# A change to a kernel

A Trainium2 kernel in raw Bass. Each change is traced through the code before it is run; then its result is given, and at the end why.

## The inputs

The reference program's inputs, by name, type and shape:

~~~text
L0_attn_hidden_states: float32 [4, 256, 512]
L0_attn_Wq: float32 [4096, 512]
L0_attn_Wk: float32 [1024, 512]
L0_attn_Wv: float32 [1024, 512]
L0_attn_Wo: float32 [512, 4096]
L0_attn_Wg: float32 [4096, 512]
L0_attn_Win: float32 [32, 512]
L0_attn_dt_bias: float32 [32]
L0_attn_A_log_bias: float32 [32]
L0_attn_gnorm_w: float32 [128]
L0_ffn_w_gate: float32 [1376, 512]
L0_ffn_w_up: float32 [1376, 512]
L0_ffn_w_down: float32 [512, 1376]
L0_c: float32 [4, 512]
L0_wmod: float32 [512, 3072]
~~~

## The kernel

This version passes the check below. Parts that the changes do not touch are left out, as marked.

~~~python
import math
from contextlib import ExitStack
import concourse.bass as bass
from concourse import mybir
ALU = mybir.AluOpType
ACT = mybir.ActivationFunctionType
F32 = mybir.dt.float32
F32R = mybir.dt.float32r
P = 128
B, L, HID = 4, 256, 512
H, KVH, D = 32, 8, 128
CHUNK = 128
INTER = 1376
EPS = 1e-5
GRP = H // KVH
KT = HID // P
NT = B * L // P
CPB = L // CHUNK
IT = -(-INTER // P)
HALF = B * L // 2
assert CHUNK == P and D == P and CPB == 2 and HALF == 512 and GRP == 4 and NT == 8
C_ID, C_COST, C_SINT, C_COS, C_SIN, C_TRI, C_SEL, C_END = 0, 128, 384, 640, 896, 1152, 1280, 1288
LANE = 32
EXP_CAP = 1e18
# ... lines 25 to 31 stand in the diff
LAST_OF = {i: max(e for e, f in enumerate(FFN) if f[0] == i) for i in range(len(W_ORDER))}
EARLY_E = 3
POOL_W = 3
TILE = 4 * HID
LN_SETS = ((0, 2), (2, 2), (4, 2), (6, 1), (7, 1))
POOL_SETS = 2
D_FIRST = 3
HEAD_AT = {2: 0, 3: 1, 4: 2, 6: 3}
HEAD_LOAD_AT = {0: 0, 2: 1, 3: 2, 5: 3}
SERIES, INNER = (13, 11, 9, 7, 5, 3), 3
CHAIN_ABS = 3
CHAIN_SQUARE = CHAIN_ABS + 4
CHAIN_G = CHAIN_SQUARE + 1 + len(SERIES) + 4
CHAIN_DIFF = CHAIN_G + 1
CHAIN_END = CHAIN_DIFF + 2
GUARD_END = 4
SA, CA, GA, SB, CB, GB = range(6)
MODS = (SA, CA, GA, GB, SB, CB)
def split_hi(engine, hi, full):
    return engine.tensor_copy(hi, full)
def split_lo(engine, lo, full, hi):
    return engine.tensor_tensor(lo, full, hi.bitcast(F32), ALU.subtract)
def three_products(pe, out, w_hi, w_lo, x_hi, x_lo, first, last):
    pe.matmul(out, w_hi, x_hi, start=first, stop=False)
    pe.matmul(out, w_hi, x_lo, start=False, stop=False)
    return pe.matmul(out, w_lo, x_hi, start=False, stop=last)
def build(nc, x_in, cT_in, wmod_in, wq_in, wg_in, wkv_in, wo_in, win_in, rows_in, gnorm_in,
          wgu_in, wd_in, cst_in, out):
    modrow = nc.dram_tensor("modrow", (2, B * HID), F32, kind="Internal").ap()
    gT_dram = nc.dram_tensor("gT_dram", (H, B * L), F32, kind="Internal").ap()
    with ExitStack() as outer:
        place = {}
        def sb(name, shape, dt=F32, side=None):
            tensor = outer.enter_context(nc.sbuf_tensor(name, shape, dt, side=side))
            place[name] = nc.sbuf_top if side else nc.sbuf_base - 4 * math.prod(shape[1:])
            return tensor
        cst = sb("cst", [P, C_TRI])
        x1 = sb("x1", [P, NT, HID])
        hT_hi = sb("hT_hi", [P, KT, B * L], F32R, "right")
        hT_lo = sb("hT_lo", [P, KT, B * L], F32R, "right")
        tok = sb("tok", [P, NT, 2, H])
        modT = sb("modT", [P, 2, KT, B])
        gnorm = sb("gnorm", [P, 1])
        raw_pair = sb("raw_pair", [P, KT, 2 * P])
# ... lines 76 to 79 left out
class Norm:
# ... lines 81 to 121 left out
    def tensor_turn(self, pe, b):
        pe.wait_ge(self.xn_done, 2 * b + 2)
        for c in range(CPB):
            for k in range(KT):
                last = self.nc.tensor.transpose(self.ps[b][:, c, k * P:(k + 1) * P],
                                                self.x1[:, 2 * b + c, k * P:(k + 1) * P], self.ident)
        last.then_inc(self.turned, 1)
    def scalar_modulate(self, act, b):
        act.wait_ge(self.turned, b + 1)
        if b >= 2:
            act.wait_ge(self.lo_done[0], b - 1)
        for k in range(KT):
            last = self.nc.scalar.activation(
                self.hf[:, b % 2, k].rearrange("p (c i) -> p c i", c=CPB),
                self.ps[b][:, :, k * P:(k + 1) * P], ACT.Identity,
                bias=self.shift[:, k, b:b + 1], scale=self.scale[:, k, b:b + 1])
        last.then_inc(self.hf_done, 1)
    def vector_split_hi(self, dve, b):
        dve.wait_ge(self.hf_done, b + 1)
        split_hi(self.nc.vector, self.hT_hi[:, :, b * L:(b + 1) * L], self.hf[:, b % 2]).then_inc(self.hi_done, 1)
    def vector_split_lo(self, dve, b):
        hi, lo = self.hT_hi[:, :, b * L:(b + 1) * L], self.hT_lo[:, :, b * L:(b + 1) * L]
        dve.wait_ge(self.hi_done, b + 1)
        split_lo(self.nc.vector, lo, self.hf[:, b % 2], hi).then_inc(self.lo_done[0], 1)
    def pool_split_lo(self, pool, b):
        hi, lo = self.hT_hi[:, :, b * L:(b + 1) * L], self.hT_lo[:, :, b * L:(b + 1) * L]
        pool.wait_ge(self.hi_done, b + 1)
        split_lo(self.nc.gpsimd, lo, self.hf[:, b % 2], hi).then_inc(self.lo_done[1], 1)
def layer(nc, ctx, place, cst, x1, hT_hi, hT_lo, tok, modT, gnorm, ident, modrow, gT_dram,
          x_in, cT_in, wmod_in, wq_in, wg_in, wkv_in, wo_in, win_in, rows_in,
          gnorm_in, cst_in, wgu_in, wd_in, out, raw_pair):
    with ExitStack() as inner:
        def sb(name, shape, dt=F32, side=None):
            tensor = ctx.enter_context(nc.sbuf_tensor(name, shape, dt, side=side))
            place[name] = nc.sbuf_top if side else nc.sbuf_base - 4 * math.prod(shape[1:])
            return tensor
        def over(name, shape, dt, address):
            return nc.alloc_sbuf_tensor_at(name, shape, dt, offset=address)
        def sem(name):
            return ctx.enter_context(nc.semaphore(name))
        wq_hi, wq_lo = (sb(n, [P, GRP, KT, D], F32R) for n in ("wq_hi", "wq_lo"))
        wg_hi, wg_lo = (sb(n, [P, GRP, KT, D], F32R) for n in ("wg_hi", "wg_lo"))
        wo_hi, wo_lo = (sb(n, [P, GRP, HID], F32R, "right") for n in ("wo_hi", "wo_lo"))
        wkv_hi, wkv_lo = (sb(n, [P, KT, 2 * D], F32R, "right") for n in ("wkv_hi", "wkv_lo"))
        raw_q, raw_g = sb("raw_q", [P, KT, D]), sb("raw_g", [P, KT, D])
        raw_kv, raw_o = raw_pair, sb("raw_o", [P, GRP, HID])
        q_lo, q_hi = (sb(n, [P, GRP, HALF], F32R) for n in ("q_lo", "q_hi"))
        q_late = over("q_late", [P, GRP, HALF], F32, place["q_hi"])
        x_mid = over("x_mid", [P, GRP, HID], F32, place["q_lo"])
        sg = sb("sg", [P, 2, GRP, HALF])
        dec = sb("dec", [P, 2, GRP, CPB, CHUNK])
        kT_hi, kT_lo = (sb(n, [P, 2, CPB * CHUNK], F32R) for n in ("kT_hi", "kT_lo"))
        kT_late = over("kT_late", [P, 2, CPB * CHUNK], F32, place["kT_hi"])
        expg = sb("expg", [P, GRP, CHUNK])
        scal = sb("scal", [P, 2 * CPB, 2, GRP])
        kr = sb("kr", [P, CPB, D])
        v = sb("v", [P, 2, D])
        v_hi, v_lo = sb("v_hi", [P, 2, CPB, D], F32R), sb("v_lo", [P, 2, CPB, D], F32R)
        cross = sb("cross", [P, GRP, CHUNK])
        prob, z = sb("prob", [P, GRP, CHUNK]), sb("z", [P, GRP, CHUNK])
        sq_parts = sb("sq_parts", [P, HALF], F32R)
        sq_top, sq_sum = sb("sq_top", [P // 2, HALF]), sb("sq_sum", [P // 2, HALF])
        prob_hi, prob_lo = (sb(n, [P, GRP, CHUNK], F32R) for n in ("prob_hi", "prob_lo"))
        rms = sb("rms", [P, HALF])
        z_hi, z_lo = sb("z_hi", [P, GRP, CHUNK], F32R), sb("z_lo", [P, GRP, CHUNK], F32R)
        sig = sb("sig", [P, HALF])
        q_cos, q_sin = sb("q_cos", [P, HALF]), sb("q_sin", [P, HALF])
        k_cos, k_sin = (q_cos[:, i * CPB * D:(i + 1) * CPB * D].rearrange("p (c d) -> p c d", c=CPB)
                        for i in range(2))
        ones = sb("ones_r", [P, P], F32R)
        eps_col = sb("eps_col", [P, 1])
        future = sb("future", [P, CHUNK])
        pairs = [ctx.enter_context(nc.psum_tensor(n, [P, 2, HALF], F32)) for n in ("ps_q_gt", "ps_kv_x", "ps_s_y", "ps_ss_o")]
        ps_q, ps_g, ps_kv, ps_x, ps_s, ps_y, ps_ss, ps_o = (pair[:, i] for pair in pairs for i in range(2))
        in_sq_top = place["sq_top"]
        def small(name, shape):
            nonlocal in_sq_top
            at, in_sq_top = in_sq_top, in_sq_top + 4 * math.prod(shape[1:])
            return over(name, shape, F32, at)
        norm_rows = [small("stats", [P, NT, 6]), small("mv", [P, NT, 2]), small("var", [P, NT]),
                     small("rstd", [P, NT])]
        gate_mag, gate_T = (small(n, [P, 2, B, KT]) for n in ("gate_mag", "gate_T"))
        sel = small("sel", [P, C_END - C_SEL])
        mod_early = small("mod_early", [P, 2, KT, B])
        silu_c = cross[:, 3].rearrange("p (k m) -> p k m", k=KT)
        win, win_hi = (w[:].rearrange("p (k h) -> p k h", k=KT) for w in (q_cos, sq_parts))
        win_lo = prob_hi
        rows = cross[:, 1, 0:2 * H].rearrange("p (r h) -> p r h", r=2)
        rate = cross[:, 1, 2 * H:3 * H]
        cT, sig_c = (cross[:, 2, i * KT * B:(i + 1) * KT * B] for i in range(2))
        z1, za, zs, zs2, zq, gdec = (
            raw_o[:, i // 2, i % 2 * NT * H:(i % 2 + 1) * NT * H].rearrange("p (t h) -> p t h", h=H)
            for i in range(6))
        zT = gT = [prob[0:H].rearrange("p h i -> p (h i)"), rms[0:H]]
        tri = cross[:, 0]
        hf = dec[:].rearrange("p s h c i -> p s h (c i)")
        gate_rows = dec[0:B * KT, 1, 0].rearrange("p c i -> p (c i)")
        wmod = {SA: q_late, CA: sg[:, 1], SB: x1[:, 0:4], CB: x1[:, 4:8], GA: q_late, GB: sg[:, 1]}
        ps_rows = {SA: ps_q, CA: ps_g, SB: ps_kv, CB: ps_kv, GA: ps_q, GB: ps_g}
        mod_part = [part[:].rearrange("p h i -> p (h i)") for part in (z, expg)]
        ps_modT = ps_y[:, 0:6 * KT * B].rearrange("p (m k b) -> p m k b", m=6, k=KT)
        ps_z, ps_glast = (ps_o[:, i * NT * H:(i + 1) * NT * H].rearrange("p (t h) -> p t h", h=H)
                          for i in range(2))
        ps_zT = ps_gT = [ps_x, ps_ss]
        norm = Norm(ctx, nc, norm_rows, x1, hT_hi, hT_lo, mod_early[:, 0], mod_early[:, 1], ident,
                    [pairs[1], pairs[3], pairs[2], pairs[3]], hf)
        grow = raw_o
        x_again = [raw[:].rearrange("p k d -> p (k d)") for raw in (raw_q, raw_g)] \
            + [x_mid[:, i] for i in range(GRP)] + [sg[:, 0, i] for i in range(2)]
        v_late = over("v_late", [P, D], F32, place["sq_parts"])
        prob_late = over("prob_late", [P, GRP, CHUNK], F32, place["prob_hi"])
        sq_whole = over("sq_whole", [P, HALF], F32, place["sq_sum"])
        w_hi, w_lo = (over(n, [P, 2, KT, 2 * P], F32R, place[at])
                      for n, at in (("wgu_hi", "wq_hi"), ("wgu_lo", "wq_lo")))
        raw_w = [raw_pair, over("raw_gu", [P, KT, 2 * P], F32, place["sg"] + 2 * TILE)]
        hf2 = over("hf2", [P, 2, KT, L], F32, place["wg_hi"])
        xn2 = over("xn2", [P, 4, HID], F32, place["wg_lo"])
        prod = [raw[:].rearrange("p k d -> p (k d)") for raw in (raw_q, raw_g)]
        cells_of = {n: [place[n] + i * TILE for i in range(count)] for n, count in
                    (("sig", 1), ("q_cos", 1), ("q_sin", 1), ("wkv_lo", 2), ("wkv_hi", 2),
                     ("wo_lo", 4), ("wo_hi", 4), ("dec", 20))}
        qT_at, sg_at = ([place[n] + i * TILE for i in range(2 * GRP)] for n in ("q_lo", "sg"))
# ... lines 244 to 254 left out
        raw_d += [raw_w[i % 2][:, j:j + 2].rearrange("p k n -> p (k n)")
                  for i in (len(W_ORDER) - 2, len(W_ORDER) - 1) for j in (0, 2)]
# ... lines 257 to 268 left out
        cos_k = cst[:, C_COS:C_COS + L].rearrange("p (c d) -> p c d", c=CPB)
        sin_k = cst[:, C_SIN:C_SIN + L].rearrange("p (c d) -> p c d", c=CPB)
# ... lines 271 to 287 left out
        y_ready = sem("y_ready")
# ... lines 289 to 302 left out
        sg_done = sem("sg_done")
# ... lines 304 to 314 left out
        plo_done = sem("plo_done")
        prob_done = sem("prob_done")
        sq_done = sem("sq_done")
# ... lines 318 to 320 left out
        zz_done = sem("zz_done")
# ... lines 322 to 413 left out
        def scale_sum(engine, who, t):
            engine.tensor_tensor(x1[:, t], x1[:, t], grow[:, t // CPB], ALU.mult)\
# ... lines 416 to 423 left out
        def _(sp):
# ... lines 425 to 483 left out
            def step(g, t, project, next_batch, next_group):
                if t % 2 == 0 and next_batch:
# ... lines 486 to 496 left out
            def load_w(i):
                sp.dma_start(raw_w[i % 2][:], wgu_in[W_ORDER[i]]).then_inc(w_loaded[i % 2], 16)
# ... lines 499 to 528 left out
            for i in range(POOL_W + 2, len(W_ORDER)):
                sp.wait_ge(wlo_done[1], i - 1 - POOL_W)
                load_w(i)
            for j in range(2):
                sp.wait_ge(wlo_done[1], len(W_ORDER) - 1 + j - POOL_W)
# ... lines 534 to 542 left out
        def _(pe):
# ... lines 544 to 564 left out
            def kv_chunk(g, b, c):
                bn = (b + 1) % B
                cut = slice((bn * CPB + c) * P, (bn * CPB + c + 1) * P)
# ... lines 568 to 571 left out
                if c == CPB - 1:
                    last.then_inc(kv_ready, 1)
            def kv_batch(g, b):
# ... lines 575 to 578 left out
                for c in range(CPB):
                    kv_chunk(g, b, c)
            def k_turn(g, b):
                pe.wait_ge(kr_done, g * 4 + (b + 2))
                pe.wait_ge(v_done, g * 4 + (b + 2))
                for c in range(CPB):
# ... lines 585 to 602 left out
            def mod_turn(slot):
                pe.wait_ge(rows_copied, slot + 1)
                part = mod_part[slot % 2]
                for k in range(KT):
                    last = nc.tensor.matmul(ps_modT[:, slot, k], part[:, k * P:(k + 1) * P], sel[:, 0:B],
# ... lines 608 to 733 left out
            def step(g, t, project, next_batch, next_group):
# ... lines 735 to 742 left out
                if c == 1 and next_batch:
# ... lines 744 to 746 left out
                if c == 0 and next_batch:
# ... lines 748 to 771 left out
            def square_sum_whole(g, t):
                pe.wait_ge(sq_done, g * 8 + (t + 1))
# ... lines 774 to 787 left out
            def ffn_gate(e):
                i, it, half = FFN[e]
                who, count = (0, i + 1) if i < POOL_W else (1, i + 1 - POOL_W)
                pe.wait_ge(whi_done, i + 1)
                pe.wait_ge(wlo_done[who], count)
                if half == 0:
                    pe.wait_ge(lo2_done[0], POOL_SETS)
                    pe.wait_ge(hf2_done, 2)
                else:
                    pe.wait_ge(lo2_done[1], len(LN_SETS) - POOL_SETS)
                if e > 0:
                    pe.wait_ge(gate_used, e)
                ffn_product(ps_g, i % 2, half, 0).then_inc(gate_ready, 1)
            def ffn_up(e):
                i, it, half = FFN[e]
                if e > 0:
                    pe.wait_ge(prod_done, e)
                ffn_product(ps_q, i % 2, half, 1).then_inc(up_ready, 1)
# ... lines 806 to 817 left out
            groups(pe, step, lambda t: None)
            g = KVH - 1
            scores_late(g, 4)
            cross_scores_late(g, 4)
            pe.wait_ge(kv_split, KVH)
            pe.wait_ge(kT_done, g * 4 + 3)
            kv_chunk(g, 2, 0)
            kv_chunk(g, 2, 1)
            y_product(g, 4)
            pe.wait_ge(prob_done, g * 8 + 5)
            scores_late(g, 5)
            out_with_sum(g, 4)
            square_sum_whole(g, 4)
            pe.wait_ge(zz_done, g * 8 + 5)
            y_product(g, 5)
            ln_turn(0)
            square_sum_whole(g, 5)
            k_turn(g, 2)
            pe.wait_ge(prob_done, g * 8 + 6)
            scores_late(g, 6)
            cross_scores_late(g, 6)
            out_with_sum(g, 5)
            ln_turn(1)
            pe.wait_ge(prob_done, g * 8 + 7)
            scores_late(g, 7)
            pe.wait_ge(zz_done, g * 8 + 6)
            y_exact(g, 6)
            out_with_sum(g, 6)
            square_sum_whole(g, 6)
            pe.wait_ge(zz_done, g * 8 + 7)
            y_exact(g, 7)
            ffn_gate(0)
            ffn_up(0)
            square_sum_whole(g, 7)
            out_with_sum(g, 7)
            ffn_gate(1)
# ... lines 854 to 863 stand in the diff
            pe.wait_ge(alo_done, max(e for e, f in enumerate(FFN) if f[2] == 0) + 1)
            for k in range(IT):
                pe.wait_ge(dlo_done, k + 1)
                down_product(0, k)
                down_product(1, k)
            for t in range(2, NT):
                if t == NT // 2:
                    pe.wait_ge(alo_done, len(FFN))
                pe.wait_ge(res_scaled, t - 1)
                for k in range(IT):
                    down_product(t, k)
        @block.scalar
        def _(act):
            def swap(g, t, first=False):
                act.wait_ge(q_ready, g * 8 + (t + 5))
                if not first:
                    act.wait_ge(rope_done, g * 8 + (t + 4))
                nc.scalar.activation(q_sin[0:64], ps_q[64:128, :], ACT.Copy)
                nc.scalar.activation(q_sin[64:128], ps_q[0:64, :], ACT.Copy).then_inc(swap_done, 1)
            def exp_gate(g, t):
                act.wait_ge(g_ready, g * 8 + (t + 5))
                nc.scalar.activation(sig[:], ps_g, ACT.Exp, scale=-1.0).then_inc(esig_done, 1)
            def sigmoid(g, t):
                act.wait_ge(cap_done, g * 8 + (t + 5))
                nc.scalar.activation(sig[:], sig[:], ACT.Ln, bias=1.0).then_inc(lsig_done, 1)
                act.wait_ge(lsig_done, g * 8 + (t + 5))
                nc.scalar.activation(sig[:], sig[:], ACT.Exp, scale=-1.0).then_inc(sig_done, 1)
            def exp_g(g, b):
                par = (b + 1) % 2
                act.wait_ge(dec_loaded, g * 64 + 16 * (b + 2))
                if b >= 0:
                    act.wait_ge(cross_done, g * 4 + (b + 1))
                nc.scalar.activation(expg[:], dec[:, par, :, 1], ACT.Exp).then_inc(expg_done, 1)
            def decays(g, t):
                bn, c = t // 2 % B, t % 2
                if c == 0:
                    act.wait_ge(mask_done, g * 4 + (t // 2 + 1))
                    act.wait_ge(scal_done, g * 4 + (t // 2 + 1))
                for h in range(GRP):
                    cell = dec[:, bn % 2, h, c]
                    last = nc.scalar.activation(cell, cell, ACT.Exp,
                                                bias=scal[:, bn % 2 * CPB + c, 0, h:h + 1])
                last.then_inc(dec_done, 1)
            def copy_v(g, b):
                act.wait_ge(kv_ready, g * 4 + (b + 2))
                ps_v = ps_kv.rearrange("p (c d) -> p c d", c=CPB)[:, :, D:2 * D]
# ... lines 910 to 914 left out
            def copy_kT(g, b, kT=kT_hi):
                act.wait_ge(kt_ready, g * 4 + (b + 2))
                nc.scalar.activation(kT[:, (b + 1) % 2], ps_kv[:, 0:CPB * P], ACT.Copy)\
# ... lines 918 to 943 left out
            act.dma_start(sel[:], cst_in[:, C_SEL:C_END]).then_inc(sel_loaded, 16)
            act.dma_start(tri, cst_in[:, C_TRI:C_SEL]).then_inc(small_loaded, 16)
# ... lines 946 to 1011 left out
            def squares(g, t):
                act.wait_ge(y_ready, g * 8 + (t + 1))
                nc.scalar.activation(sq_sum[:], ps_y[0:64], ACT.Square)
                nc.scalar.activation(sq_top[:], ps_y[64:128], ACT.Square).then_inc(sq_done, 1)
            def inverse_rms(g, t):
                act.wait_ge(ss_ready, g * 8 + (t + 1))
                nc.scalar.activation(rms[:], ps_ss, ACT.Ln, bias=eps_col[:], scale=1.0 / D)\
# ... lines 1019 to 1033 left out
            def step(g, t, project, next_batch, next_group):
# ... lines 1035 to 1064 left out
            def copy_v_whole(g, b):
                act.wait_ge(kv_ready, g * 4 + (b + 2))
                act.wait_ge(ss_ready, g * 8 + 4)
                ps_v = ps_kv.rearrange("p (c d) -> p c d", c=CPB)[:, :, D:2 * D]
                nc.scalar.activation(v[:, (b + 1) % 2], ps_v[:, 0], ACT.Copy)
                nc.scalar.activation(v_late[:], ps_v[:, 1], ACT.Copy).then_inc(v_done, 1)
            def squares_whole(g, t):
                act.wait_ge(y_ready, g * 8 + (t + 1))
                act.wait_ge(ss_ready, g * 8 + t)
                nc.scalar.activation(sq_whole[:], ps_y, ACT.Square).then_inc(sq_done, 1)
            def split_w_hi(i):
                act.wait_ge(w_loaded[i % 2], 16 * (i // 2 + 1))
                if i >= 2:
                    act.wait_ge(up_ready, LAST_OF[i - 2] + 1)
                nc.scalar.activation(w_hi[:, i % 2], raw_w[i % 2][:], ACT.Copy).then_inc(whi_done, 1)
            def ln_rstd(s):
                first, count = LN_SETS[s]
                span = slice(first, first + count)
                act.wait_ge(var2_done, s + 1)
                nc.scalar.activation(var[:, span], var[:, span], ACT.Ln).then_inc(lnvar2_done, 1)
                act.wait_ge(lnvar2_done, s + 1)
                nc.scalar.activation(rstd[:, span], var[:, span], ACT.Exp, scale=-0.5).then_inc(rstd2_done, 1)
            def ln_modulate(s):
                first, count = LN_SETS[s]
                b = first // CPB
# ... lines 1090 to 1099 left out
            def ffn_exp(e):
                act.wait_ge(gate_ready, e + 1)
                if e >= 2:
                    act.wait_ge(alo_done, e - 1)
                nc.scalar.activation(prod[e % 2], ps_g, ACT.Exp, scale=-1.0).then_inc(fexp_done, 1)
            def ffn_sigmoid(e):
                act.wait_ge(fcap_done, e + 1)
                nc.scalar.activation(prod[e % 2], prod[e % 2], ACT.Ln, bias=1.0).then_inc(flog_done, 1)
                act.wait_ge(flog_done, e + 1)
                nc.scalar.activation(prod[e % 2], prod[e % 2], ACT.Exp, scale=-1.0).then_inc(fsig_done, 1)
            def ffn_silu(e):
                act.wait_ge(gate_ready, e + 1)
                act.wait_ge(alo_done, e - 1)
                nc.scalar.activation(prod[e % 2], ps_g, ACT.Silu).then_inc(gate_used, 1)
            def ffn_hi(e):
                i, it, half = FFN[e]
                act.wait_ge(prod_done, e + 1)
                nc.scalar.activation(a_hi[it, half][:], prod[e % 2], ACT.Copy).then_inc(ahi_done, 1)
# ... lines 1118 to 1122 left out
            groups(act, step, lambda t: None)
            g = KVH - 1
            split_w_hi(0)
            copy_v_whole(g, 2)
            decays(g, 5)
            squares_whole(g, 4)
            ln_rstd(0)
            split_w_hi(1)
            split_prob_hi(g, 5)
            inverse_rms(g, 4)
            exp_g(g, 2)
            squares_whole(g, 5)
            ln_modulate(0)
            copy_kT(g, 2, kT_late)
            act.wait_ge(o_ready, g * 8 + 5)
            split_z_hi(g, 4)
            ln_rstd(1)
            decays(g, 6)
            inverse_rms(g, 5)
            decays(g, 7)
            act.wait_ge(o_ready, g * 8 + 6)
            split_z_hi(g, 5)
            ln_modulate(1)
            squares_whole(g, 6)
            inverse_rms(g, 6)
            act.wait_ge(o_ready, g * 8 + 7)
            split_z_hi(g, 6)
            ffn_exp(0)
            squares_whole(g, 7)
            ffn_sigmoid(0)
            ln_rstd(2)
            split_w_hi(2)
            inverse_rms(g, 7)
            ffn_hi(0)
            act.wait_ge(o_ready, g * 8 + 8)
            split_z_hi(g, 7)
# ... lines 1159 to 1178 stand in the diff
                        split_d_hi(k)
            act.wait_ge(up_ready, len(FFN))
            for k in range(D_FIRST, IT):
                split_d_hi(k)
        @block.vector
        def _(dve):
            def split_head_lo_g(g, j):
                dve.wait_ge(wh_hi_done, g * 4 + (j + 1))
                split_lo(nc.vector, wg_lo[:, j], raw_g[:], wg_hi[:, j])
            def split_head_lo_q(g, j):
                split_lo(nc.vector, wq_lo[:, j], raw_q[:], wq_hi[:, j]).then_inc(wh_split, 1)
            def split_head_lo(g, j):
                split_head_lo_g(g, j)
                split_head_lo_q(g, j)
            def split_kv_lo(g):
                dve.wait_ge(kv_hi_done, g + 1)
                split_lo(nc.vector, wkv_lo[:], raw_kv[:], wkv_hi[:]).then_inc(kv_split, 1)
            def split_o_lo(g):
                dve.wait_ge(wo_hi_done, g + 1)
                split_lo(nc.vector, wo_lo[:, 0:2], raw_o[:, 0:2], wo_hi[:, 0:2]).then_inc(wo_split, 1)
            def copy_scalars(g, b, first=False):
                t0 = (b + 1) % B * CPB
                if first:
                    dve.wait_ge(chain, CHAIN_END)
                nc.vector.tensor_copy(scal[:, t0 % 4:t0 % 4 + CPB],
                                      tok[:, t0:t0 + CPB, :, group_slice(g, b, GRP)])\
                    .then_inc(scal_done, 1)
            def split_v_lo(g, b):
                bn = (b + 1) % B
                dve.wait_ge(v_done, g * 4 + (b + 2))
                ps_v = ps_kv.rearrange("p (c d) -> p c d", c=CPB)[:, :, D:2 * D]
                split_lo(nc.vector, v_lo[:, bn % 2], ps_v, v_hi[:, bn % 2]).then_inc(vlo_done, 1)
            def rotate_k(g, b, t=0, late=False):
                ps_k = ps_kv.rearrange("p (c d) -> p c d", c=CPB)
                dve.wait_ge(v_done, g * 4 + (b + 2))
                if b >= 0:
# ... lines 1215 to 1245 left out
            def split_k_lo(g, b):
                dve.wait_ge(kT_done, g * 4 + (b + 2))
                split_lo(nc.vector, kT_lo[:, (b + 1) % 2], ps_kv[:, 0:CPB * P], kT_hi[:, (b + 1) % 2])\
# ... lines 1249 to 1309 left out
            def first_mask():
# ... lines 1311 to 1313 left out
                nc.vector.tensor_tensor(cells, cells,
                                        future[:].unsqueeze(1).broadcast_to([P, GRP * CPB, CHUNK]),
# ... lines 1316 to 1387 left out
            split_q_lo(0, -3)
            rotate_q_cos(0, -2)
            rotate_q_add(0, -2)
            chunk_end()
            decay_bias()
            cap(0, -2)
            state_weight()
            copy_scalars(0, -1, True)
            split_q_lo(0, -2)
            gate(0, -2)
            rotate_q_cos(0, -1)
            first_mask()
            rotate_q_add(0, -1)
            late_modT(4, 0.0)
            late_modT(5, 1.0)
            cap(0, -1)
            split_q_lo(0, -1)
            dve.wait_ge(zeros_done, 32)
            def probabilities(g, t, prob=prob):
                tile = t % NT
                dve.wait_ge(s_ready, g * 8 + (t + 1))
                dve.wait_ge(dec_done, g * 8 + (t + 1))
                nc.vector.tensor_tensor(prob[:], ps_s.rearrange("p (h i) -> p h i", h=GRP),
                                        dec[:, tile // 2 % 2, :, tile % 2], ALU.mult).then_inc(prob_done, 1)
            def cross_probabilities(g, t):
                b = t // 2
                dve.wait_ge(x_ready, g * 4 + (b + 1))
                dve.wait_ge(expg_done, g * 4 + (b + 1))
                for h in range(GRP):
                    last = nc.vector.scalar_tensor_tensor(
                        cross[:, h], ps_x[:, h * P:(h + 1) * P], scal[:, t % 4, 1, h:h + 1],
                        expg[:, h], ALU.mult, ALU.mult)
                last.then_inc(cross_done, 1)
            def sum_squares(g, t):
                dve.wait_ge(sq_done, g * 8 + (t + 1))
                nc.vector.tensor_tensor(sq_sum[:], sq_sum[:], sq_top[:], ALU.add).then_inc(sqsum_done, 1)
            def gated_y(g, t):
                half = t // 4
                dve.wait_ge(zlo_done, g * 8 + (t + 1))
                dve.wait_ge(sg_done, g * 8 + (4 * half + 4))
                nc.vector.tensor_tensor(z[:], ps_y.rearrange("p (h i) -> p h i", h=GRP),
                                        sg[:, half, :, rows_of(t)], ALU.mult).then_inc(zz_done, 1)
            def split_squares_lo(g, t):
                dve.wait_ge(sqhi_done, g * 8 + (t + 1))
                split_lo(nc.vector, sq_parts[64:128], sq_sum[:], sq_parts[0:64]).then_inc(sqlo_done, 1)
            def split_prob_lo(g, t, tail=False):
                if tail:
                    dve.wait_ge(prob_done, g * 8 + (t + 1))
                    split_hi(nc.vector, prob_hi[:], prob[:]).then_inc(phi_done, 1)
                dve.wait_ge(phi_done, g * 8 + (t + 1))
                split_lo(nc.vector, prob_lo[:], prob[:], prob_hi[:]).then_inc(plo_done, 1)
            def normed_z(g, t):
                dve.wait_ge(zz_done, g * 8 + (t + 1))
                dve.wait_ge(rms_done, g * 8 + (t + 1))
                nc.vector.tensor_tensor(z[:], z[:], rms[:].rearrange("p (h i) -> p h i", h=GRP),
                                        ALU.mult).then_inc(z_done, 1)
            def split_z_lo(g, t):
                dve.wait_ge(zhi_done, g * 8 + (t + 2))
                split_lo(nc.vector, z_lo[:], z[:], z_hi[:]).then_inc(zlo_done, 1)
            def step(g, t, project, next_batch, next_group):
                b, c = t // 2, t % 2
                heads, keys = next_group and t in HEAD_AT, next_group and t == GRP + 1
                gate(g, t - 1)
# ... lines 1451 to 1464 stand in the diff
                split_squares_lo(g, t)
                if c == 1 and (next_group or b == 0):
                    split_k_lo(g, b)
                if next_group:
                    split_q_lo(g, t)
                add_out(g, t)
                if c == 0:
                    cap(g, t)
                if heads:
                    split_head_lo(g + 1, HEAD_AT[t])
                if c == 0:
                    copy_scalars(g, b)
                if t == 0:
                    split_o_lo(g)
                probabilities(g, t + 1)
                if c == 1:
                    cap(g, t)
                normed_z(g, t)
                split_prob_lo(g, t + 1)
                split_z_lo(g, t)
                if keys:
                    split_kv_lo(g + 1)
            def gate_y(g, t):
                dve.wait_ge(sq_done, g * 8 + (t + 1))
                dve.wait_ge(zlo_done, g * 8 + (t + 1))
                dve.wait_ge(sg_done, g * 8 + 8)
                nc.vector.tensor_tensor(z[:], ps_y.rearrange("p (h i) -> p h i", h=GRP),
                                        sg[:, 1, :, rows_of(t)], ALU.mult).then_inc(zz_done, 1)
            def ln_stats(t):
                if t < POOL_TILES:
                    dve.wait_ge(residual[0], t + 1)
                else:
                    dve.wait_ge(residual[1], t - POOL_TILES + 1)
                nc.vector.bn_stats(stats[:, t], x1[:, t]).then_inc(stats2_done, 1)
                dve.wait_ge(stats2_done, t + 1)
                nc.vector.bn_aggr(mv[:, t], stats[:, t]).then_inc(mv2_done, 1)
            def scale_out(g, t):
                dve.wait_ge(ga_loaded, 16)
                dve.wait_ge(o_ready, g * 8 + (t + 1))
                nc.vector.tensor_tensor(x1[:, t - 1], ps_o, grow[:, (t - 1) // CPB], ALU.mult)\
# ... lines 1505 to 1508 left out
            def ln_variance(s):
                first, count = LN_SETS[s]
                span = slice(first, first + count)
                dve.wait_ge(mv2_done, first + count)
                nc.vector.tensor_scalar(var[:, span], mv[:, span, 1], EPS, None, ALU.add).then_inc(var2_done, 1)
            def ln_normalise(s):
                first, count = LN_SETS[s]
                dve.wait_ge(rstd2_done, s + 1)
                if s >= 2:
                    dve.wait_ge(turned2, s - 1)
                for t in range(first, first + count):
                    nc.vector.tensor_scalar(xn2[:, t % 4], x1[:, t], mv[:, t, 0:1], rstd[:, t:t + 1],
                                            ALU.subtract, ALU.mult).then_inc(xn2_done, 1)
# ... lines 1522 to 1534 left out
            def split_w_lo(i):
                dve.wait_ge(whi_done, i + 1)
                split_lo(nc.vector, w_lo[:, i % 2], raw_w[i % 2][:], w_hi[:, i % 2]).then_inc(wlo_done[1], 1)
            def ffn_cap(e):
                dve.wait_ge(fexp_done, e + 1)
                nc.vector.tensor_scalar(prod[e % 2], prod[e % 2], EXP_CAP, None, ALU.min)\
                    .then_inc(fcap_done, 1)
            def ffn_gated(e):
                dve.wait_ge(fsig_done, e + 1)
                nc.vector.tensor_tensor(prod[e % 2], ps_g, prod[e % 2], ALU.mult).then_inc(gate_used, 1)
            def ffn_prod(e):
                dve.wait_ge(gate_used, e + 1)
                dve.wait_ge(up_ready, e + 1)
                nc.vector.tensor_tensor(prod[e % 2], ps_q, prod[e % 2], ALU.mult).then_inc(prod_done, 1)
            def ffn_lo(e):
                i, it, half = FFN[e]
                dve.wait_ge(ahi_done, e + 1)
                split_lo(nc.vector, a_lo[it, half][:], prod[e % 2], a_hi[it, half][:]).then_inc(alo_done, 1)
# ... lines 1553 to 1560 left out
            ln_stats(0)
            gate(g, 3)
            ln_stats(1)
            gate_y(g, 4)
            ln_variance(0)
# ... lines 1566 to 1570 left out
            ln_normalise(0)
            rotate_k(g, 2, 4, True)
            ln_stats(2)
            normed_z(g, 4)
            copy_scalars(g, 2)
            ln_stats(3)
            ln_hi(0)
            ln_variance(1)
            split_z_lo(g, 4)
            ln_normalise(1)
            gate_y(g, 5)
            dve.wait_ge(plo_done, g * 8 + 6)
            dve.wait_ge(y_ready, g * 8 + 6)
            probabilities(g, 6)
            normed_z(g, 5)
            scale_out(g, 5)
            split_z_lo(g, 5)
            probabilities(g, 7, prob_late)
            ln_hi(1)
            gate_y(g, 6)
            cross_probabilities(g, 6)
            scale_out(g, 6)
            dve_residual(5)
            ln_stats(4)
            normed_z(g, 6)
            ln_stats(5)
            ln_variance(2)
            split_z_lo(g, 6)
            ffn_cap(0)
            gate_y(g, 7)
            ffn_gated(0)
            ln_normalise(2)
            ffn_prod(0)
            normed_z(g, 7)
            ffn_lo(0)
            scale_out(g, 7)
            split_z_lo(g, 7)
            dve_residual(6)
            ffn_cap(1)
            ln_stats(6)
            ln_variance(3)
# ... lines 1612 to 1639 stand in the diff
                        split_d_lo(k)
            for k in range(D_FIRST, IT):
                split_d_lo(k)
            dve.wait_ge(gb_loaded, 16)
            for t in range(NT):
                dve.wait_ge(down_ready, t + 1)
                if t >= 2:
                    dve.wait_ge(out_stored[t % 2], 16 * (t // 2))
                nc.vector.tensor_tensor(res[t % 2][:], down_bank(t), grow[:, t // CPB], ALU.mult)\
                    .then_inc(res_scaled, 1)
                dve.wait_ge(res_scaled, t + 1)
                nc.vector.tensor_tensor(res[t % 2][:], res[t % 2][:], x1[:, t], ALU.add).then_inc(res_done, 1)
        @block.gpsimd
        def _(pool):
            def mask(g, b):
                cells = dec[:, (b + 1) % 2].rearrange("p h c i -> p (h c) i")
                pool.wait_ge(expg_done, g * 4 + (b + 2))
                nc.gpsimd.tensor_tensor(cells, cells,
                                        future[:].unsqueeze(1).broadcast_to([P, GRP * CPB, CHUNK]),
                                        ALU.add).then_inc(mask_done, 1)
            def split_late_o(g):
                pool.wait_ge(wo_late_hi, g + 1)
                split_lo(nc.gpsimd, wo_lo[:, 2:4], raw_o[:, 2:4], wo_hi[:, 2:4]).then_inc(wo_late, 1)
            def rotate_q_sin(g, t):
                pool.wait_ge(swap_done, g * 8 + (t + 5))
                q2 = q_sin[:].rearrange("p (b i) -> p b i", b=2)
                nc.gpsimd.tensor_tensor(q2, q2, sinT, ALU.mult).then_inc(qsin_done, 1)
            nc.gpsimd.memset(silu_c, 0.0).then_inc(silu_zero, 1)
            nc.gpsimd.memset(eps_col[:], EPS)
            nc.gpsimd.memset(future[:], 0.0).then_inc(future_done, 1)
            nc.gpsimd.memset(ones[:].bitcast(F32), 1.0).then_inc(ones_done, 1)
            nc.gpsimd.memset(wo_hi[:].bitcast(F32), 0.0)
            nc.gpsimd.memset(wo_lo[:, 0:2].bitcast(F32), 0.0).then_inc(wo_split, 1)
            nc.gpsimd.memset(wo_lo[:, 2:4].bitcast(F32), 0.0).then_inc(wo_late, 1)
            nc.gpsimd.memset(z_hi[:].bitcast(F32), 0.0).then_inc(zhi_done, 1)
            nc.gpsimd.memset(z_lo[:].bitcast(F32), 0.0).then_inc(zlo_done, 1)
            pool.wait_ge(future_done, 1)
            nc.gpsimd.affine_select(out=future[:], in_=future[:], compare_op=ALU.is_ge, fill=MASKED,
                                    base=0, pattern=[[1, CHUNK]], channel_multiplier=-1)\
                .then_inc(future_done, 1)
            for b in range(B // 2, B):
                norm.pool_split_lo(pool, b)
            pool.wait_ge(tables_loaded, 16)
            for t in range(-4, 0):
                rotate_q_sin(0, t)
            def step(g, t, project, next_batch, next_group):
                b, c = t // 2, t % 2
                if project:
# ... lines 1688 to 1694 stand in the diff
                if t < 3:
                    pool.wait_ge(sums_done, KVH * NT - (NT - 1) + t + 1)
                    scale_sum(nc.gpsimd, 0, t)
                add_x(nc.gpsimd, pool, 0, t, t)
            def split_w_lo(i):
                pool.wait_ge(whi_done, i + 1)
                split_lo(nc.gpsimd, w_lo[:, i % 2], raw_w[i % 2][:], w_hi[:, i % 2]).then_inc(wlo_done[0], 1)
            def ln_lo(s):
                first, count = LN_SETS[s]
                at, full = slice(first * P, (first + count) * P), hf2[:, s % 2, :, 0:count * P]
                pool.wait_ge(hi2_done, s + 1)
                split_lo(nc.gpsimd, hT_lo[:, :, at], full, hT_hi[:, :, at]).then_inc(lo2_done[0], 1)
            def between(t):
                if t in (1, 2):
                    residual_tile(t - 1)
            groups(pool, step, between)
            residual_tile(2)
            split_w_lo(0)
            residual_tile(3)
            mask(KVH - 1, 2)
            split_w_lo(1)
            ln_lo(0)
            residual_tile(4)
            ln_lo(1)
            split_w_lo(2)
def constants():
    import numpy as np
    cst = np.zeros((P, C_END), np.float32)
    cst[:, C_ID:C_ID + P] = np.eye(P)
    cst[:, C_SEL:C_SEL + B] = np.tile(np.eye(LANE)[:, 0:B], (P // LANE, 1))
    cst[:, C_TRI:C_TRI + P] = np.triu(np.ones((P, P)))
    inv = (np.float32(1.0) / np.float32(10000.0) ** (np.arange(0, D, 2, dtype=np.float32) / np.float32(D)))
    ang = np.arange(L, dtype=np.float32)[:, None] * inv.astype(np.float32)
    cos = np.concatenate([np.cos(ang)] * 2, axis=1).astype(np.float32)
    sin = np.concatenate([-np.sin(ang), np.sin(ang)], axis=1).astype(np.float32)
    cst[:, C_COST:C_COST + L] = cos.T
    cst[:, C_SINT:C_SINT + L] = sin.T
    cst[:, C_COS:C_COS + L] = cos.reshape(CPB, P, D).transpose(1, 0, 2).reshape(P, L)
    cst[:, C_SIN:C_SIN + L] = sin.reshape(CPB, P, D).transpose(1, 0, 2).reshape(P, L)
# ... lines 1734 to 1772 left out
~~~

## The check

Each version is built for the chip and then run in the instruction-level simulator with its race detector on. The run must end, and the outputs must be finite and agree with the reference within bounds. A version can fail by a data race, a semaphore race, a deadlock, NaN or inf, wrong values, a read of memory that it has not written, or a refusal by the build. The simulator fills memory that was never written with NaN and refuses most reads of bytes that still belong to an earlier tile.

## Change 1, to the kernel above

~~~diff
--- before.py
+++ after.py
@@ -25,7 +25,7 @@
 MASKED = -1e30
 DT_FLOOR = 1e-20
 POOL_TILES = 5
-FIRST_W = 2
+FIRST_W = 3
 W_ORDER = list(range(IT)) + list(range(FIRST_W))
 FFN = [(i, it, half) for i, it in enumerate(W_ORDER)
        for half in ((0,) if i < FIRST_W else (1,) if i >= IT else (0, 1))]
@@ -854,10 +854,10 @@
             out_with_sum(g, 8)
             ffn_up(1)
             ln_turn(2)
+            ffn_gate(2)
             ln_turn(3)
-            ffn_gate(2)
+            ffn_up(2)
             ln_turn(4)
-            ffn_up(2)
             for e in range(EARLY_E, len(FFN)):
                 ffn_gate(e)
                 ffn_up(e)
@@ -1159,20 +1159,19 @@
             ffn_exp(1)
             ffn_sigmoid(1)
             ln_rstd(3)
+            ln_rstd(4)
             ffn_hi(1)
+            split_w_hi(3)
+            ffn_silu(2)
             ln_modulate(2)
-            ln_rstd(4)
             ln_modulate(3)
-            ffn_exp(2)
+            ffn_hi(2)
             ln_modulate(4)
-            split_w_hi(3)
-            ffn_sigmoid(2)
-            ffn_hi(2)
             for e in range(EARLY_E, len(FFN)):
                 i, it, half = FFN[e]
+                if e == LAST_OF[i - 1] + 1 and i + 1 < len(W_ORDER):
+                    split_w_hi(i + 1)
                 ffn_silu(e)
-                if e > EARLY_E and e == LAST_OF[i - 1] + 1 and i + 1 < len(W_ORDER):
-                    split_w_hi(i + 1)
                 ffn_hi(e)
                 if e == len(FFN) - 4:
                     for k in range(D_FIRST):
@@ -1451,14 +1450,12 @@
                 if c == 1:
                     split_v_lo(g, b)
                     rotate_k(g, b, t, not next_group)
-                if c == 1:
-                    sum_squares(g, t)
                 rotate_q_cos(g, t, not next_group and t > 0)
                 if c == 0:
                     cross_probabilities(g, t)
-                    sum_squares(g, t)
-                if c == 1:
+                else:
                     gated_y(g, t)
+                sum_squares(g, t)
                 rotate_q_add(g, t, not next_group)
                 if c == 0:
                     gated_y(g, t)
@@ -1612,28 +1609,26 @@
             ffn_gated(1)
             scale_out(g, 8)
             dve_residual(7)
+            ln_stats(7)
+            ln_variance(4)
             ffn_prod(1)
             ln_normalise(3)
-            ln_stats(7)
-            ln_variance(4)
             ffn_lo(1)
+            split_w_lo(3)
+            ln_normalise(4)
             ln_hi(2)
-            ln_normalise(4)
+            ffn_prod(2)
             ln_lo(2)
             ln_hi(3)
             ln_lo(3)
-            ffn_cap(2)
+            ffn_lo(2)
             ln_hi(4)
             ln_lo(4)
-            ffn_gated(2)
-            split_w_lo(3)
-            ffn_prod(2)
-            ffn_lo(2)
             for e in range(EARLY_E, len(FFN)):
                 i, it, half = FFN[e]
+                if e == LAST_OF[i - 1] + 1 and i + 1 < len(W_ORDER):
+                    split_w_lo(i + 1)
                 ffn_prod(e)
-                if e > EARLY_E and e == LAST_OF[i - 1] + 1 and i + 1 < len(W_ORDER):
-                    split_w_lo(i + 1)
                 ffn_lo(e)
                 if e == len(FFN) - 4:
                     for k in range(D_FIRST):
@@ -1688,7 +1683,7 @@
                     rotate_q_sin(g, t)
                 if t == 0:
                     split_late_o(g)
-                if c == 1 and next_batch:
+                if c == 0 and next_batch:
                     mask(g, b)
             def residual_tile(t):
                 pool.wait_ge(ga_loaded, 16)
~~~

### Trace

1. Hunks, in the diff's order.
 - `FIRST_W` 2→3: `W_ORDER`, `FFN`, `LAST_OF`, and through them the `up_ready` and `wlo_done` counts.
 - Tensor tail: `ffn_gate(2)` before `ln_turn(3)`, `ffn_up(2)` before `ln_turn(4)`; banks `ps_g`, `ps_q`.
 - Scalar tail: `ln_rstd(4)` and `split_w_hi(3)` earlier; `ffn_exp(2)`/`ffn_sigmoid(2)` become `ffn_silu(2)`; `split_w_hi(i + 1)` before `ffn_silu(e)`.
 - Vector `step`: at odd t, `sum_squares` goes from before `rotate_q_cos` to after `gated_y`; touches `ps_y`, `z`, `sq_sum`.
 - Vector tail: `ffn_cap(2)` and `ffn_gated(2)` gone; `ln_stats(7)`, `ln_variance(4)`, `split_w_lo(3)`, `ln_normalise(4)`, `ffn_prod(2)` moved; `split_w_lo(i + 1)` before `ffn_prod(e)`.
 - Pool `step`: `mask(g, b)` at even t.

2. Counts after `FIRST_W = 3`. IT = 11, so `W_ORDER` has 14 entries. `FFN`: e = 0, 1, 2 are i = 0, 1, 2 half 0; e = 3..18 are i = 3..10, two halves each; e = 19, 20, 21 are i = 11, 12, 13 half 1. The length is 22, as before (2 + 18 + 2). `LAST_OF` is 0, 1, 2, 4, 6, ..., 18, 19, 20, 21. `EARLY_E` = 3 now opens a fresh weight, i = 3.

3. Is every weight split once? At e = 3, `LAST_OF[2] + 1` = 3, so split 4 runs; e = 4 gives no match; e = 5 gives split 5; e = 17 gives 11; e = 19 gives 12; e = 20 gives 13; e = 21 fails `i + 1 < len(W_ORDER)`. With 0..3 in the preamble, all 14 are covered. `wlo_done[1]` ends at 11 (weights 3..13). The load loop's waits run from 1 (i = 5) to 9 (i = 13), and the two waits after it are 10 and 11. All can be met.

4. Can a split overwrite a weight in use? `split_w_hi(4)` writes slot 0 after `up_ready >= LAST_OF[2] + 1` = 3, hence after both products of weight 2. A middle trip, `split_w_hi(8)` at e = 11, waits `up_ready >= LAST_OF[6] + 1` = 11. The last, `split_w_hi(13)` at e = 20, waits 20, weight 11's only entry. `split_w_lo` follows through `whi_done`. Slot reuse holds.

5. Does `ffn_silu(2)` keep the semaphore and buffer rules? It waits `gate_ready >= 3` and `alo_done >= 1`, so `prod[0]` is past `ffn_lo(0)`. It increments `gate_used` to 3, after the two vector increments, because `ffn_gate(2)` waits `gate_used >= 2`. `ffn_prod(2)` waits `gate_used >= 3` and `up_ready >= 3`. The removed cap and gate take `fcap_done`, `fsig_done` and their consumers for e = 2 away together.

6. Does the new tail order lock up? Vector `ln_variance(4)` needs `dve_residual(7)`, after `out_with_sum(g, 8)`, which precedes `ffn_up(1)`. Scalar `ln_rstd(4)` then runs before `ffn_hi(1)`, and `ffn_prod(1)` comes after `ln_variance(4)`, so no cycle. `split_w_hi(3)` waits `up_ready >= 2`, before `ln_turn(2)`. `ffn_silu(2)` needs `ffn_gate(2)`, before `ln_turn(3)`. `ffn_prod(2)` needs `ffn_up(2)`, after `ln_turn(3)`, whose input `ln_normalise(3)` has been issued earlier. `ffn_hi(2)` precedes `ln_modulate(4)`, while vector issues `ffn_prod(2)` before `ln_hi(4)`. The printed waits order without a cycle. The body of `ln_turn` and most of `ln_modulate` are left out.

7. `raw_d` and the first down splits: `len(FFN) - 4` is 18 in both versions, but weight 12 is now split at e = 19. A `raw_d[0..2]` placed in `raw_w` would matter; the list's first entries are left out, and the `+=` puts the `raw_w` pieces last. No fault can be shown.

8. Pool `mask` at even t. It waits `expg_done >= g * 4 + (b + 2)`, given by `exp_g(g, b)`, which waits `cross_done >= g * 4 + (b + 1)`, incremented by `cross_probabilities` at even t. The count and the load order (`dec_loaded`) stay right. The pool may block before `rotate_q_sin(g, t + 1)`; whether scalar reaches `exp_g` without that result is in left-out lines. Open, not shown to fail.

9. Vector `step`, the moved `sum_squares`. Old order at t = 1: `rotate_k`, `sum_squares`, `rotate_q_cos`, `gated_y`. New order: `rotate_k`, `rotate_q_cos`, `gated_y`, `sum_squares`. Even t is unchanged: `cross_probabilities`, `sum_squares`, `rotate_q_add`, `gated_y`.
 `gated_y` holds two waits: `zlo_done >= g * 8 + (t + 1)` and `sg_done >= g * 8 + (4 * half + 4)`. It then reads `ps_y`. It names neither `y_ready` nor `sq_done`. `sum_squares` waits `sq_done >= g * 8 + (t + 1)`, and scalar `squares` increments that after its own `y_ready` wait and its two reads of `ps_y`. So the old order carried both facts to `gated_y`: y is written, and the scalar reads of that bank are over.

10. Does anything else carry them? For g = 0, t = 1, `zlo_done >= 2` is met by the pool memset (1) and `split_z_lo(0, 0)` in the previous vector step; that is about tile 0. `sg_done >= 4` is about the gates of the half. `split_v_lo` and the visible part of `rotate_k` wait `v_done`, a copy of `ps_kv`. `gate(g, t - 1)` and `rotate_q_cos` concern the gate and q; their waits are left out, as is part of `rotate_k`. None of the printed waits reaches `squares(0, 1)`. At t = 3 and t = 7 the same pair is missing.
 By contrast `gate_y`, used in the tail where `sum_squares` is absent, begins with `dve.wait_ge(sq_done, g * 8 + (t + 1))` before the same read.

11. Consequence. If y is not complete, the vector read meets the tensor write of `ps_y`. Even if a q wait implied that y was written, scalar `squares` reads `ps_y[0:64]` and `ps_y[64:128]` in the same bank. The Trainium skill's PSUM page says two different engines on one bank and quadrant at once raise a collision, reads against reads included. Nothing printed separates these reads. The later `sum_squares` wait comes too late.

12. Weighing. The FFN reorder closes on its counts; `mask` stays open only through unseen lines. The unordered `ps_y` access recurs in every odd tile from the first group, before any tail code, and a race detector needs no bad timing to report it. An unseen scalar-dependent wait in `rotate_k` or `rotate_q_cos` could still save it. The forecast is a data race on `ps_y` at `gated_y(0, 1)`.

Verdict before the run: it fails with a data race (chance of passing: 32 in 100).

### Result

The version failed with a data race.

~~~text
PsumBankConflict: PSUM bank conflict (core 0): DVE READ(ps_s_y) and the earlier PE WRITE(ps_s_y) both use PSUM bank 5, partitions 0-31, and nothing orders them: the earlier instruction is PE instruction #335 and engine DVE is only synchronized with PE instructions through #331.
Prior Instruction I-782 :  PE Matmult wait:S[plo_done]>=R[PE_tmp_776] out=[dt.float32@ps_s_y_set+512:[[1024, 128], [1, 512]]] in=[dt.float32r@prob_lo_set:[[512, 128], [1, 512]], dt.float32r@v_hi_set+128:[[512, 128], [1, 128]]] start_tensor_calc=False stop_tensor_calc=True tile_size=(128, 128) tile_position=(0, 0)  update:S[y_ready]++1
Current Instruction I-3962 : DVE TensorTensor wait:S[sg_done]>=R[DVE_tmp_3880] out=[dt.float32@z_set:[[512, 128], [1, 512]]] in=[dt.float32@ps_s_y_set+512:[[1024, 128], [1, 512]], dt.float32@sg_set+128:[[4096, 128], [512, 4], [1, 128]]] op=AluOpType.mult  update:S[zz_done]++1
~~~

## Trying a fix

Steps 9 to 11 found this fault. The DVE read of `ps_s_y` that updates `zz_done` is `gated_y`; the PE write updating `y_ready` is #335, while DVE is synchronized through #331. Waiting on `sq_done` inside `gated_y`, as `gate_y` does, covers every odd tile and `squares`' reads, and keeps the moved `sum_squares`.

~~~diff
--- before.py
+++ after.py
@@ -1423,4 +1423,5 @@
             def gated_y(g, t):
                 half = t // 4
+                dve.wait_ge(sq_done, g * 8 + (t + 1))
                 dve.wait_ge(zlo_done, g * 8 + (t + 1))
                 dve.wait_ge(sg_done, g * 8 + (4 * half + 4))
~~~

`squares` waits on `y_ready` and increments `sq_done` after its reads, so both the PE write and the scalar reads precede `gated_y`. `zz_done` now comes before `sum_squares` at odd t, but `split_squares_lo` already read `sq_sum` after `gated_y` in the passing version, so its reuse was guarded later still. The wait was met earlier in the old order, so no cycle is expected. Pool `mask` and the tail remain the main risks. Chance of passing: 77 in 100.

The patched version passed the check.

The pass confirms that the `sq_done` wait in `gated_y` closes the reported conflict in the simulator; the patched version was not run on a chip. It cures the fault and keeps the moved `sum_squares`, giving up only a start of `gated_y` before `squares` ends. At even t the wait is redundant, so the `else` branch of `step` was another place for it. That the guard on reusing `sq_sum` is "later still" is inferred, because that guard is not printed.

## Why change 1 failed

The deciding rule comes from the check's message and from the Trainium skill's PSUM page: accesses by two engines to one bank and quadrant must be ordered. Before the change, `sum_squares` stood ahead of `gated_y` on the in-order vector queue and supplied that order. By that page a chip overlap raises `PSUM_COLLISION` and spoils the read, and an early read takes an unfinished y; so the result on a chip can be wrong too (not run).

The trace in hindsight. The forecast was right. Steps 9 and 10 decided it, and both hold.

Steps 6, 7, 8 and 10 leaned on left-out lines. The message closes the doubt of step 12 that an unseen wait "could still save it". The patched version keeps the FFN reorder, the weight splits that step 7 weighs against `raw_d`, and the even-t `mask`, and it passes, so nothing that steps 6 to 8 left open failed in the simulator. The separate clash with scalar `squares` in step 11 is not named in the message, and no run tested it alone.

To carry over. When an operation is moved later on its engine's queue, list the waits it carried and check whether the operations it used to precede, here a PSUM read without its own producer wait, relied on them.
